# Redistribution of the FFN feature work through the per-step instruction schedule of the pipelined conv-attention and MoE-FFN kernel

A Trainium2 kernel in raw Bass, reviewed for correctness before it was run.

## The reference

~~~python
import numpy as np
import jax
import jax.numpy as jnp
def _softmax(x, axis=-1):
    return jax.nn.softmax(x, axis=axis)
def _gelu(x):
    return jax.nn.gelu(x, approximate=True)
def _silu(x):
    return jax.nn.silu(x)
def _sigmoid(x):
    return jax.nn.sigmoid(x)
def _layernorm(x, axis=-1, eps=1e-05):
    m = jnp.mean(x, axis=axis, keepdims=True)
    v = jnp.var(x, axis=axis, keepdims=True)
    return (x - m) / jnp.sqrt(v + eps)
def _scatter_add(tgt, idx, src, axis=0):
    return tgt.at[idx].add(src)
def _segment_sum(src, seg, n):
    return jax.ops.segment_sum(src, seg, n)
kernel_name = 'mk_metaformer_d1_conv_nchw512_r2_c18b30'
def setup_inputs(seed: int=0):
    np.random.seed(seed)
    _w = jnp.asarray
    def _rec_inputs():
        import jax
        import jax.numpy as jnp
        _gk = jax.random.key(seed)
        x = -0.0003929 + 0.9999 * jax.random.normal(jax.random.fold_in(_gk, 1), (8, 256, 32, 32), jnp.float32)
        return x
    x = _rec_inputs()
    def _L0_conv_setup():
        import jax, jax.numpy as jnp
        import numpy as np
        DIM = 8
        EPS_ATT = 1e-15
        BN_EPS = 1e-05
        def conv2d(x, w, groups=1, padding=0):
            return jax.lax.conv_general_dilated(x, w, window_strides=(1, 1), padding=[(padding, padding), (padding, padding)], dimension_numbers=('NCHW', 'OIHW', 'NCHW'), feature_group_count=groups)
        key = jax.random.key(seed)
        ks = jax.random.split(key, 8)
        B, C, H, W = (8, 256, 32, 32)
        TD = 256
        s = lambda k, shape, fan: jax.random.normal(k, shape, jnp.float32) * (1.0 / np.sqrt(fan))
        return {'x': jax.random.normal(ks[0], (B, C, H, W), jnp.float32), 'qkv_w': s(ks[1], (3 * TD, C, 1, 1), C), 'agg_dw_w': s(ks[2], (3 * TD, 1, 5, 5), 25), 'agg_pw_w': s(ks[3], (3 * TD, 3 * TD // (3 * 32), 1, 1), 8), 'proj_w': s(ks[4], (C, 2 * TD, 1, 1), 2 * TD), 'bn_gamma': jnp.ones((C,), jnp.float32), 'bn_beta': jnp.zeros((C,), jnp.float32), 'bn_mean': jax.random.normal(ks[5], (C,), jnp.float32) * 0.1, 'bn_var': jax.random.uniform(ks[6], (C,), jnp.float32, 0.5, 1.5)}
    _L0_conv_all = _L0_conv_setup()
    _L0_conv_in = {k: v for k, v in _L0_conv_all.items() if k in ('qkv_w', 'agg_dw_w', 'agg_pw_w', 'proj_w', 'bn_gamma', 'bn_beta', 'bn_mean', 'bn_var')}
    del _L0_conv_all
    def _L0_ffn_setup():
        import jax, jax.numpy as jnp
        import numpy as np
        N_CONST = 6
        PARTITIONS_OF_6 = [(6,), (5, 1), (4, 2), (4, 1, 1), (3, 3), (3, 2, 1), (3, 1, 1, 1), (2, 2, 2), (2, 2, 1, 1), (2, 1, 1, 1, 1), (1, 1, 1, 1, 1, 1)]
        N_EXPERTS = 6
        TOP_K = 2
        def _partition_weights():
            w = np.zeros((len(PARTITIONS_OF_6), N_EXPERTS), dtype=np.float32)
            for i, partition in enumerate(PARTITIONS_OF_6):
                for j, part in enumerate(partition):
                    if j < N_EXPERTS:
                        w[i, j] = part / N_CONST
            return jnp.asarray(w)
        key = jax.random.key(seed)
        ks = jax.random.split(key, 6)
        B, S, D, F, E, P = (32, 1024, 256, 341, 6, 11)
        scale_in = 1.0 / np.sqrt(D)
        scale_hid = 1.0 / np.sqrt(F)
        return {'x': jax.random.normal(ks[0], (B, S, D), dtype=jnp.float32), 'router_w': jax.random.normal(ks[1], (P, D), dtype=jnp.float32) * scale_in, 'W1': jax.random.normal(ks[2], (E, D, F), dtype=jnp.float32) * scale_in, 'b1': jax.random.normal(ks[3], (E, F), dtype=jnp.float32) * 0.01, 'W2': jax.random.normal(ks[4], (E, F, D), dtype=jnp.float32) * scale_hid, 'b2': jax.random.normal(ks[5], (E, D), dtype=jnp.float32) * 0.01}
    _L0_ffn_all = _L0_ffn_setup()
    _L0_ffn_in = {k: v for k, v in _L0_ffn_all.items() if k in ('router_w', 'W1', 'b1', 'W2', 'b2')}
    del _L0_ffn_all
    return {'x': x, 'L0_conv_qkv_w': _L0_conv_in['qkv_w'], 'L0_conv_agg_dw_w': _L0_conv_in['agg_dw_w'], 'L0_conv_agg_pw_w': _L0_conv_in['agg_pw_w'], 'L0_conv_proj_w': _L0_conv_in['proj_w'], 'L0_conv_bn_gamma': _L0_conv_in['bn_gamma'], 'L0_conv_bn_beta': _L0_conv_in['bn_beta'], 'L0_conv_bn_mean': _L0_conv_in['bn_mean'], 'L0_conv_bn_var': _L0_conv_in['bn_var'], 'L0_ffn_router_w': _L0_ffn_in['router_w'], 'L0_ffn_W1': _L0_ffn_in['W1'], 'L0_ffn_b1': _L0_ffn_in['b1'], 'L0_ffn_W2': _L0_ffn_in['W2'], 'L0_ffn_b2': _L0_ffn_in['b2']}
def reference(x, L0_conv_qkv_w, L0_conv_agg_dw_w, L0_conv_agg_pw_w, L0_conv_proj_w, L0_conv_bn_gamma, L0_conv_bn_beta, L0_conv_bn_mean, L0_conv_bn_var, L0_ffn_router_w, L0_ffn_W1, L0_ffn_b1, L0_ffn_W2, L0_ffn_b2):
    import jax
    import jax.numpy as jnp
    def _L0_conv_ref(x, qkv_w, agg_dw_w, agg_pw_w, proj_w, bn_gamma, bn_beta, bn_mean, bn_var):
        import jax, jax.numpy as jnp
        import numpy as np
        DIM = 8
        EPS_ATT = 1e-15
        BN_EPS = 1e-05
        def conv2d(x, w, groups=1, padding=0):
            return jax.lax.conv_general_dilated(x, w, window_strides=(1, 1), padding=[(padding, padding), (padding, padding)], dimension_numbers=('NCHW', 'OIHW', 'NCHW'), feature_group_count=groups)
        B, _, H, W = x.shape
        qkv = conv2d(x, qkv_w)
        dw_groups = agg_dw_w.shape[0]
        pw_groups = qkv.shape[1] // agg_pw_w.shape[1]
        agg = conv2d(qkv, agg_dw_w, groups=dw_groups, padding=2)
        agg = conv2d(agg, agg_pw_w, groups=pw_groups)
        ms = jnp.concatenate([qkv, agg], axis=1)
        n_h = ms.shape[1] // (3 * DIM)
        t = ms.reshape(B, n_h, 3 * DIM, H * W).transpose(0, 1, 3, 2)
        q = jax.nn.relu(t[..., :DIM])
        k = jax.nn.relu(t[..., DIM:2 * DIM])
        v = t[..., 2 * DIM:]
        v = jnp.concatenate([v, jnp.ones(v.shape[:-1] + (1,), v.dtype)], axis=-1)
        kv = jnp.einsum('bhnd,bhne->bhde', k, v)
        out = jnp.einsum('bhnd,bhde->bhne', q, kv)
        out = out[..., :-1] / (out[..., -1:] + EPS_ATT)
        out = out.transpose(0, 1, 3, 2).reshape(B, n_h * DIM, H, W)
        out = conv2d(out, proj_w)
        inv = jax.lax.rsqrt(bn_var + BN_EPS) * bn_gamma
        out = out * inv[:, None, None] + (bn_beta - bn_mean * inv)[:, None, None]
        return out
    def _L0_ffn_ref(x, router_w, W1, b1, W2, b2):
        import jax, jax.numpy as jnp
        import numpy as np
        N_CONST = 6
        PARTITIONS_OF_6 = [(6,), (5, 1), (4, 2), (4, 1, 1), (3, 3), (3, 2, 1), (3, 1, 1, 1), (2, 2, 2), (2, 2, 1, 1), (2, 1, 1, 1, 1), (1, 1, 1, 1, 1, 1)]
        N_EXPERTS = 6
        TOP_K = 2
        def _partition_weights():
            w = np.zeros((len(PARTITIONS_OF_6), N_EXPERTS), dtype=np.float32)
            for i, partition in enumerate(PARTITIONS_OF_6):
                for j, part in enumerate(partition):
                    if j < N_EXPERTS:
                        w[i, j] = part / N_CONST
            return jnp.asarray(w)
        pw = _partition_weights()
        token_repr = x.mean(axis=1)
        logits = token_repr @ router_w.T
        probs = jax.nn.softmax(logits, axis=-1)
        topk_vals, topk_idx = jax.lax.top_k(probs, TOP_K)
        topk_vals = topk_vals / topk_vals.sum(axis=-1, keepdims=True)
        expert_weights = jnp.einsum('bk,bke->be', topk_vals, pw[topk_idx])
        expert_weights = jnp.where(expert_weights > 1e-06, expert_weights, 0.0)
        h = jax.nn.gelu(jnp.einsum('bsd,edf->ebsf', x, W1) + b1[:, None, None, :], approximate=False)
        out_e = jnp.einsum('ebsf,efd->ebsd', h, W2) + b2[:, None, None, :]
        return jnp.einsum('be,ebsd->bsd', expert_weights, out_e)
    def _gn(v, G=32, eps=1e-05):
        B_, C_, H_, W_ = v.shape
        g = v.reshape(B_, G, C_ // G, H_, W_)
        m = jnp.mean(g, axis=(2, 3, 4), keepdims=True)
        s = jnp.var(g, axis=(2, 3, 4), keepdims=True)
        return ((g - m) / jnp.sqrt(s + eps)).reshape(v.shape)
    def _ln_c(v, eps=1e-06):
        m = jnp.mean(v, axis=1, keepdims=True)
        s = jnp.var(v, axis=1, keepdims=True)
        return (v - m) / jnp.sqrt(s + eps)
    def _ln_t(v, eps=1e-05):
        m = jnp.mean(v, axis=-1, keepdims=True)
        s = jnp.var(v, axis=-1, keepdims=True)
        return (v - m) / jnp.sqrt(s + eps)
    def _to_tokens(v):
        B_, C_, H_, W_ = v.shape
        return v.reshape(B_, C_, H_ * W_).transpose(0, 2, 1)
    def _from_tokens(t, like):
        B_, C_, H_, W_ = like.shape
        return t.transpose(0, 2, 1).reshape(B_, C_, H_, W_)
    x = x + _L0_conv_ref(_ln_c(x), L0_conv_qkv_w, L0_conv_agg_dw_w, L0_conv_agg_pw_w, L0_conv_proj_w, L0_conv_bn_gamma, L0_conv_bn_beta, L0_conv_bn_mean, L0_conv_bn_var)
    t = _to_tokens(x)
    t = t + _L0_ffn_ref(_ln_t(t), L0_ffn_router_w, L0_ffn_W1, L0_ffn_b1, L0_ffn_W2, L0_ffn_b2)
    x = _from_tokens(t, x)
    return x
_drawn_inputs = setup_inputs
def setup_inputs(seed=0):
    import zlib
    import numpy as np
    out = dict(_drawn_inputs(seed))
    spreads = {'L0_conv_bn_gamma': (1.0, 0.6), 'L0_conv_bn_beta': (0.0, 0.1)}
    factors = {'L0_conv_bn_var': 17.264, 'L0_ffn_b1': 8.0, 'L0_ffn_b2': 8.0, 'L0_conv_agg_pw_w': 2.971}
    for name, (base, spread) in spreads.items():
        noise = np.random.default_rng([zlib.crc32(name.encode()), seed]).standard_normal(out[name].shape)
        drawn = base * np.exp(spread * noise) if base else spread * noise
        out[name] = jnp.asarray(drawn.astype(out[name].dtype))
    for name, factor in factors.items():
        out[name] = (out[name] * factor).astype(out[name].dtype)
    return out
~~~

## The kernel before

This version passed the check below.

Parts that the change does not touch are left out, as marked.

~~~python
import numpy as np
from contextlib import ExitStack
import concourse.bass as bass
from concourse import mybir
F32 = mybir.dt.float32
F16 = mybir.dt.float16
U32 = mybir.dt.uint32
ALU = mybir.AluOpType
ACT = mybir.ActivationFunctionType
AX_X = mybir.AxisListType.X
P = 128
B, C, HH, WW = 8, 256, 32, 32
T = HH * WW
CT = C // P
QKV = 3 * C
QT = QKV // P
DIM = 8
TAPS = 5
E, F = 6, 341
FT = (E * F + P - 1) // P
NP_ = 11
CH = 512
NCH = T // CH
TT = T // P
HG = P // DIM
RD = P + HG
WB = 2
GB = 4
LAG = 3
X_SCALE, W_SCALE, G_SCALE = 256.0, 64.0, 16.0
EARLY = 12
LN_C_EPS, LN_T_EPS, ATT_EPS, BN_EPS = 1e-6, 1e-5, 1e-15, 1e-5
CENTER = (TAPS // 2) * TAPS + TAPS // 2
LAST_TAP = CENTER + 1
BASE_TAPS = [CENTER + TAPS, CENTER - TAPS, CENTER - 1, CENTER + 2 * TAPS, CENTER - 2 * TAPS, CENTER - 2,
             CENTER + TAPS + 1, CENTER - TAPS - 1]
def base_taps(first, m):
    return (0 if m < 2 else len(BASE_TAPS)) if first else 3
def tap_order(first, pair):
    skip = BASE_TAPS[:base_taps(first, 2 * pair)] + [CENTER, LAST_TAP]
    return [CENTER] + [t for t in range(TAPS * TAPS) if t not in skip] + [LAST_TAP, None]
def tap_ops(first, pair):
    return sum(2 * len(tap_order(first, p)) for p in range(pair))
def schedule(a, d, c, f):
    o = []
    first_f = EARLY if f and not d and c else 0
    last_f = EARLY if f and d and not a else 0
    features = [(0, n) for n in range(first_f, NCH * FT)] if f else []
    features += [(1, n) for n in range(last_f)]
    todo = list(features)
    def second(k):
        e, n = features[k]
        o.append(("second", n, e))
        if n % FT == FT - 1:
            o.append(("final", n // FT))
    def ffn(k):
        for _ in range(k):
            if todo:
                k = len(features) - len(todo)
                e, n = todo.pop(0)
                o.append(("ffn", n, e))
                if k > 0:
                    o.append(("gsplit", features[k - 1][1], features[k - 1][0]))
                if k >= LAG:
                    second(k - LAG)
    def with_base(items):
        for item in items:
            o.append(item)
            o.extend(waiting[:at_a_time])
            del waiting[:at_a_time]
    def qkv(m):
        with_base(("qkv", m, ch) for ch in range(NCH))
    def agg(*ms):
        o.extend(("agg", m, ch) for m in ms for ch in range(NCH))
    first = d and not c
    waiting = [("base", 1, m, i) for m in range(2, QT) for i in range(base_taps(first, m))] if d else []
    at_a_time = 6 if first else 1
    def spread_out(items, every):
        for n, item in enumerate(items):
            o.append(item)
            if n % every == every - 1:
                ffn(1)
    if d:
        qkv(4)
        qkv(5)
    if a:
        o.extend([("squares", 0), ("sums", 0)])
    if a and not d:
        o.append(("weights", 0))
    if c:
        agg(4, 5)
        ffn(1)
        at_a_time = 2
        with_base([("kv", 1, 0), ("kv", 1, 1)])
        at_a_time = 1
        o.append(("mask", 1))
    if a:
        o.append(("stats", 0, 0))
    ffn(1)
    if a:
        o.extend([("stats", 0, 1), ("rnorm", 0)])
    if c:
        spread_out([("att", 1, t) for t in range(TT)], 2)
        o.append(("scale", 1))
    ffn(2)
    if a:
        o.extend([("rbc", 0, ch) for ch in range(NCH)] + [("apply", 0)])
    if a and not d:
        o.append(("weights", 1))
    if c:
        o.extend(("back", 1, ch, g) for ch in range(NCH) for g in range(2))
    ffn(1)
    if a:
        o.extend([("high", 0), ("low", 0)])
    if c:
        with_base(("proj", ch, m) for ch in range(NCH) for m in range(CT))
    ffn(1)
    if d:
        o.append(("relu_q",))
        spread_out([("tok", t) for t in range(2)], 2)
    if c:
        o.extend([("squares", 1), ("sums", 1)])
    if d:
        spread_out([("tok", t) for t in range(2, TT)], 2)
        with_base([("kv", 0, 0), ("kv", 0, 1)])
        o.append(("mask", 0))
    if c:
        o.extend([("stats", 1, 0), ("rnorm", 1)])
    ffn(1)
    if d:
        spread_out([("att", 0, t) for t in range(TT)], 2)
        o.append(("scale", 0))
    if c:
        o.extend([("rbc", 1, ch) for ch in range(NCH)] + [("apply", 1)])
    ffn(2)
    if d:
        o.extend(("back", 0, ch, g) for ch in range(NCH) for g in range(2))
    if c:
        o.extend([("high", 1), ("usum",), ("low", 1)])
    if a:
        qkv(0)
        qkv(1)
    if c:
        o.append(("logits",))
    ffn(1)
    o.extend(waiting)
    if d:
        agg(0, 1)
    waiting = [("base", 0, m, i) for m in range(2) for i in range(base_taps(not d, m))] if a else []
    ffn(2)
    if a:
        qkv(2)
    if d:
        with_base(("agg", m, ch) for m in (2, 3) for ch in range(NCH))
    o.extend(waiting)
    if c and not a:
        o.append(("exp",))
    ffn(len(todo))
    if f:
        o.append(("gsplit", features[-1][1], features[-1][0]))
        second(len(features) - LAG)
    for ch in range(NCH):
        if a:
            o.append(("qkv", 3, ch))
        if f:
            second(len(features) - LAG + 1 + ch)
    if c and a:
        o.append(("exp",))
    return o
BANKED = ("qkv", "agg", "kv", "stats", "rbc", "att", "back", "proj", "tok", "logits", "ffn")
def fills(order):
    return {it: n for n, it in enumerate([it for it in order if it[0] in BANKED])}
def past(s, k):
    return not isinstance(s, int) or s >= k
def build(nc, x, w_qkv, w_dw, w_pw, w_proj, bn, bn_rows, w_router, w1, b1, w2, b2, parts, out):
    with ExitStack() as ctx:
        def sb(name, shape, dt=F32):
            return ctx.enter_context(nc.sbuf_tensor(name, shape, dt))
        def sem(name):
            return ctx.enter_context(nc.semaphore(name))
        wqh, wql = (sb(n, [P, CT, QKV], F16) for n in ("wqh", "wql"))
        w1h, w1l = (sb(n, [P, CT, FT * P], F16) for n in ("w1h", "w1l"))
        w2h, w2l = (sb(n, [P, FT, C], F16) for n in ("w2h", "w2l"))
        wp = sb("wp", [P, 2 * CT, C])
        pw = sb("pw", [P, QT, P])
        dww = sb("dww", [P, QT, TAPS * TAPS])
        b1s = sb("b1s", [P, FT])
        b2s = sb("b2s", [P, CT, E])
        rws = sb("rws", [P, CT, NP_])
        pws = sb("pws", [P, FT + E, NP_])
        bnc = sb("bnc", [P, 4, CT])
        ident = sb("ident", [P, P])
        blk = sb("blk", [P, P])
        hm = sb("hm", [P, HG])
        mean_w = sb("mean_w", [P, P])
        spread = sb("spread", [P, P])
        iota11 = sb("iota11", [P, NP_])
        pbias = sb("pbias", [P, CT])
        xa = sb("xa", [P, CT, T])
        nrm = sb("nrm", [P, CT, T])
        xh, xl = (sb(n, [P, CT, T], F16) for n in ("xh", "xl"))
        yrs = [sb(f"yr{i}", [P, CT, T]) for i in range(2)]
        ths, tls = ([sb(f"{n}{i}", [P, CT, T], F16) for i in range(2)] for n in ("th", "tl"))
        rb = sb("rb", [P, T])
        qkvs = sb("qkvs", [P, QT, T])
        dwo = sb("dwo", [P, QT, T])
        qr = sb("qr", [P, 2, T])
        kt = sb("kt", [P, TT, 2, P])
        vt = sb("vt", [P, TT, 2, P + 2])
        ac = sb("ac", [P, 2, T])
        kvr = sb("kvr", [P, 2, P + 1])
        kvm = sb("kvm", [P, 2, RD])
        tapb = sb("tapb", [P, 2, T])
        den = sb("den", [P, TT, 2, HG])
        sum_b = sb("sum_b", [P, 2, CH])
        hb = sb("hb", [P, GB, CH])
        gh, gl = (sb(n, [P, GB, CH], F16) for n in ("gh", "gl"))
        st = [sb(f"st{i}", [P, 2, TT]) for i in range(2)]
        sv = [sb(f"sv{i}", [P, 4, TT]) for i in range(2)]
        mhalf = sb("mhalf", [P, TT])
        us = sb("us", [P, CT])
        lg = sb("lg", [P, 16])
        mx = sb("mx", [P, 8])
        ix = sb("ix", [P, 8], U32)
        rt = sb("rt", [P, 16])
        ex = sb("ex", [P, 16])
        wsel = sb("wsel", [P, 2, NP_])
        ewt = sb("ewt", [P, FT + E, NP_])
        ewr = sb("ewr", [P, FT + E])
        ews = [sb(f"ew{i}", [P, FT + E]) for i in range(2)]
        obt = sb("obt", [P, CT, E])
        ewg = [sb(f"ewg{i}", [P, FT + E]) for i in range(2)]
        obs = [sb(f"ob{i}", [P, CT]) for i in range(2)]
        w1r = dwo[:, 0:4, :].rearrange("p (k a) n -> p k (a n)", k=CT)
        wqr = dwo[:, 4:6, :].rearrange("p a n -> p (a n)")[:, 0:CT * QKV].rearrange("p (k n) -> p k n", k=CT)
        w2r = [yr[:].rearrange("p a (t n) -> p (a t) n", n=C) for yr in yrs]
        bnr = qr[:, :, 0:C]
        dacc = ctx.enter_context(nc.psum_tensor("dacc", [P, 2, T], F32))
        acc = ctx.enter_context(nc.psum_tensor("acc", [P, CT, CH], F32))
        wbk = [ctx.enter_context(nc.psum_tensor(f"wbk{i}", [P, CH], F32)) for i in range(WB)]
        wq_loaded = sem("wq_loaded")
        w1_loaded = sem("w1_loaded")
        bn_loaded = sem("bn_loaded")
        w_loaded = sem("w_loaded")
        x_loaded = sem("x_loaded")
        yr_loaded = sem("yr_loaded")
        w2_loaded = sem("w2_loaded")
        out_stored = sem("out_stored")
        mean_made = sem("mean_made")
        consts_made = sem("consts_made")
        setup_pool = sem("setup_pool")
        q_means = sem("q_means")
        w1_means = sem("w1_means")
        q_centred = sem("q_centred")
        w1_centred = sem("w1_centred")
        q_high = sem("q_high")
        w_high = sem("w_high")
        q_split = sem("q_split")
        weights_ready = sem("weights_ready")
        bn_root = sem("bn_root")
        setup_dve = sem("setup_dve")
        bank_filled = sem("bank_filled")
        bank_drained = sem("bank_drained")
        squared = [sem(f"squared{i}") for i in range(2)]
        summed = [sem(f"summed{i}") for i in range(2)]
        ln_chain = [sem(f"ln_chain{i}") for i in range(2)]
        diag_made = [sem(f"diag_made{i}") for i in range(2)]
        normed = [sem(f"normed{i}") for i in range(2)]
        high_made = [sem(f"high_made{i}") for i in range(2)]
        low_made = [sem(f"low_made{i}") for i in range(2)]
        taps = sem("taps")
        tap_scaled = sem("tap_scaled")
        tap_added = sem("tap_added")
        kvm_made = [sem(f"kvm_made{i}") for i in range(2)]
        rden_made = [sem(f"rden_made{i}") for i in range(2)]
        att_scaled = [sem(f"att_scaled{i}") for i in range(2)]
        q_relued = sem("q_relued")
        y_made = sem("y_made")
        u_made = sem("u_made")
        max_made = sem("max_made")
        exp_made = sem("exp_made")
        route = sem("route")
        g_high = sem("g_high")
        g_scaled = sem("g_scaled")
        g_low = sem("g_low")
        summed_up = sem("summed_up")
        acc_drained = sem("acc_drained")
        out_made = sem("out_made")
        ew_chain = sem("ew_chain")
        pool_gate = sem("pool_gate")
        dve_gate = sem("dve_gate")
        SEED = 4
        NB = CT * NCH
        ROUTE = 13
        block = ctx.enter_context(nc.Block())
        KINDS = [(1, 0, 0, 0), (1, 1, 0, 0), (1, 1, 1, 0), (1, 1, 1, 1), (0, 1, 1, 1), (0, 0, 1, 1), (0, 0, 0, 1)]
        FULL = KINDS[3]
        ORD = {k: schedule(*k) for k in KINDS}
        FIL = {k: fills(o) for k, o in ORD.items()}
        NF = {k: len(f) for k, f in FIL.items()}
        assert all(n % WB == 0 for n in NF.values()) and B % 2 == 0
        def tail(kind, s, it):
            before = FULL if kind == FULL and past(s, 4) else KINDS[KINDS.index(kind) - 1]
            return NF[before] - (FIL[before][it] + 1)
        def is_first(j):
            return isinstance(j, int) and j == 0
        def taps_done(j, pair):
            if is_first(j):
                return tap_ops(True, pair)
            return j * tap_ops(False, QT // 2) + (tap_ops(True, QT // 2) - tap_ops(False, QT // 2)
                                                  + tap_ops(False, pair))
        def base_done(j, m):
            def before(first, m):
                return sum(base_taps(first, i) for i in range(m))
            if is_first(j):
                return before(True, m)
            return j * before(False, QT) + (before(True, QT) - before(False, QT) + before(False, m))
        def drained_qkv(kind, s, base, d, m):
            if d == 1 and m < 4:
                return base - tail(kind, s, ("qkv", m, NCH - 1))
            return base + (FIL[kind]["qkv", m, NCH - 1] + 1)
        def clip(tap):
            dy, dx = tap // TAPS - TAPS // 2, tap % TAPS - TAPS // 2
            oy, iy, ny = max(0, -dy), max(0, dy), HH - abs(dy)
            ox, ix, nx = max(0, -dx), max(0, dx), WW - abs(dx)
            return (slice(oy, oy + ny), slice(ox, ox + nx)), (slice(iy, iy + ny), slice(ix, ix + nx))
        def final_first(kind):
            o = ORD[kind]
            return kind[3] and o.index(("final", 0)) < o.index(("proj", 0, 0))
        def run_steps(eng, step, peeled=4):
            base = 0
            for s in range(peeled):
                step(KINDS[min(s, 3)], s, s % 2, base)
                base += NF[KINDS[min(s, 3)]]
            pairs = (B - 4) // 2
            with eng.Fori(0, pairs) as it:
                step(FULL, it * 2 + peeled, peeled % 2, it * (2 * NF[FULL]) + base)
                step(FULL, it * 2 + (peeled + 1), 1 - peeled % 2, it * (2 * NF[FULL]) + (base + NF[FULL]))
            base += 2 * pairs * NF[FULL]
# ... lines 340 to 384 left out
        def _(pe):
# ... lines 386 to 402 left out
            def step(kind, s, par, base):
# ... lines 404 to 408 left out
                for it in ORD[kind]:
# ... lines 410 to 426 left out
                    elif what == "agg":
# ... lines 428 to 434 left out
                        else:
                            for i in range(CH // P):
                                o = c * CH + i * P
                                last = nc.tensor.matmul(b[:, i * P:(i + 1) * P], dwo[:, m, o:o + P], pw[:, m, :],
                                                        start=True, stop=True)
                    elif what == "tok":
                        t = it[1]
                        if t == 0:
# ... lines 443 to 446 left out
                    elif what == "kv":
                        h, g = it[1:]
                        if g == 0:
                            src = ("agg", 5, NCH - 1) if h else ("tok", TT - 1)
                            pe.wait_ge(bank_drained, base + (FIL[kind][src] + 1))
                        for t in range(TT):
                            last = nc.tensor.matmul(b[:, 0:P + 1], kt[:, t, g, :], vt[:, t, g, 0:P + 1],
                                                    start=(t == 0), stop=(t == TT - 1))
                    elif what == "att":
                        h, t = it[1:]
                        if t == 0:
# ... lines 458 to 478 left out
                    elif what == "stats":
# ... lines 480 to 482 left out
                        for q in src:
                            pe.wait_ge(summed[L], jj * 2 + (q + 1))
                            data = rb[:, :] if q == 0 else nrm[:, 0, :]
                            for t in range(TT):
                                last = nc.tensor.matmul(b[:, q * TT + t:q * TT + t + 1], data[:, t * P:(t + 1) * P],
                                                        mean_w[:, 0:1], start=True, stop=True)
                    elif what == "rbc":
# ... lines 490 to 493 left out
                    elif what == "logits":
                        pe.wait_ge(u_made, j * 2 + 2)
                        for k in range(CT):
                            last = nc.tensor.matmul(b[:, 0:NP_], us[:, k:k + 1].to_broadcast([P, P]), rws[:, k, :],
                                                    start=(k == 0), stop=(k == CT - 1))
                    elif what == "ffn":
                        f, e = it[1:]
                        c, t = f // FT, f % FT
# ... lines 502 to 526 left out
        def _(act):
            act.wait_ge(consts_made, 1)
            act.sem_inc(acc_drained, SEED)
            def step(kind, s, par, base):
# ... lines 531 to 536 left out
                for it in ORD[kind]:
# ... lines 538 to 570 left out
                    if what == "high":
                        L = it[1]
# ... lines 573 to 577 left out
                    if what == "gsplit":
                        f, e = it[1:]
                        if f == 0:
                            act.wait_ge(route, (jf + e) * ROUTE + ROUTE)
                        act.wait_ge(bank_drained, base + (FIL[kind]["ffn", f, e] + 1))
                        w = ewg[1 - par if e == 0 else par][:, f % FT:f % FT + 1]
                        nc.scalar.activation(gh[:, f % GB, :], hb[:, f % GB, :], ACT.Copy, scale=w).then_inc(g_high, 1)
                        continue
                    if what == "squares":
                        L = it[1]
# ... lines 588 to 596 left out
                    if what == "relu_q":
                        for g in range(2):
                            nc.scalar.activation(qr[:, g, :], qkvs[:, g, :], ACT.Relu).then_inc(q_relued, 1)
                        continue
                    if what == "usum":
                        for m in range(CT):
                            act.wait_ge(normed[1], j * 2 + 2)
# ... lines 604 to 641 left out
                    elif what == "agg":
# ... lines 643 to 649 left out
                        else:
                            last = nc.scalar.activation(vt[:, tl, m - 4, 0:P], bt, ACT.Copy)
                    elif what == "tok":
                        t = it[1]
                        bt = b[:].rearrange("p (a g n) -> p a g n", a=2, g=2)
                        nc.scalar.activation(kt[:, t, :, :], bt[:, 0], ACT.Relu)
                        last = nc.scalar.activation(vt[:, t, :, 0:P], bt[:, 1], ACT.Copy)
                    elif what == "kv":
                        last = nc.scalar.activation(kvr[:, it[2], :], b[:, 0:P + 1], ACT.Copy)
                    elif what == "att":
                        t = it[2]
                        bt = b[:, 0:2 * RD].rearrange("p (g n) -> p g n", g=2)
# ... lines 662 to 673 left out
                    elif what == "stats":
                        L, i = it[1:]
                        if L == 0:
                            last = nc.scalar.activation(st[0][:, i, :], b[:, i * TT:(i + 1) * TT], ACT.Copy)
                        else:
                            last = nc.scalar.activation(st[1][:].rearrange("p a b -> p (a b)"), b[:, 0:2 * TT], ACT.Copy)
                    elif what == "rbc":
                        L, c = it[1:]
                        last = nc.scalar.activation(rb[:, c * CH:(c + 1) * CH], b[:], ACT.Copy)
                    elif what == "logits":
                        last = nc.scalar.activation(lg[:, 0:NP_], b[:, 0:NP_], ACT.Copy)
                    elif what == "ffn":
                        f = it[1]
                        last = nc.scalar.activation(hb[:, f % GB, :], b[:], ACT.Gelu, bias=b1s[:, f % FT:f % FT + 1],
# ... lines 688 to 691 left out
        def _(pool):
# ... lines 693 to 725 left out
            def norm_scale(L, jj, eps, kind, base):
# ... lines 727 to 738 left out
                nc.gpsimd.tensor_tensor(rb[:].rearrange("p (t n) -> p t n", n=P),
                                        ident[:].unsqueeze(1).to_broadcast([P, TT, P]),
                                        sv[L][:, 3, :].unsqueeze(2).to_broadcast([P, TT, P]),
                                        ALU.mult).then_inc(diag_made[L], 1)
            def norm_apply(L, src, kind, base):
# ... lines 744 to 753 left out
            def scale_att(h, jj):
                for c in range(NCH):
# ... lines 756 to 759 left out
                    nc.gpsimd.tensor_tensor(v, v, r, ALU.mult).then_inc(att_scaled[h], 1)
            def lows(L, jj, high, low):
                for m in range(CT):
                    pool.wait_ge(high_made[L], jj * 2 + (m + 1))
                    nc.gpsimd.tensor_tensor(low[:, m, :], nrm[:, m, :], high[:, m, :], ALU.subtract
                                            ).then_inc(low_made[L], 1)
            def step(kind, s, par, base):
                j = s - 2
                jf = s - 3
                for it in ORD[kind]:
# ... lines 770 to 786 left out
                    elif what == "low":
                        L = it[1]
# ... lines 789 to 791 left out
                    elif what == "apply":
                        L = it[1]
# ... lines 794 to 822 left out
        def _(dve):
# ... lines 824 to 866 left out
            def rden_task(h, c, j, par, kind, base):
                dve.wait_ge(bank_drained, base + (FIL[kind]["att", h, (c + 1) * (CH // P) - 1] + 1))
                tl = slice(c * (CH // P), (c + 1) * (CH // P))
                nc.vector.reciprocal(den[:, tl], den[:, tl]).then_inc(rden_made[h], 1)
# ... lines 871 to 915 left out
            DIVIDE = {44: (2, 1, 0), 47: (2, 1, 1), 104: (1, 0, 0), 107: (1, 0, 1)}
            CARRIED = {8: "max", 16: "route"}
            OWN = {128: "max", 136: "route"}
# ... lines 919 to 987 left out
def kernel(x, L0_conv_qkv_w, L0_conv_agg_dw_w, L0_conv_agg_pw_w, L0_conv_proj_w, L0_conv_bn_gamma, L0_conv_bn_beta,
# ... lines 989 to 1019 left out
    args = [nc.dram_tensor(n, a.shape, F32, kind="ExternalInput").ap() for n, a in arrays.items()]
    out = nc.dram_tensor("out", (B, C, T), F32, kind="ExternalOutput").ap()
# ... lines 1022 to 1025 left out
~~~

## The change

Each pipeline step interleaves four stages of different samples, and `schedule` decides where the FFN's 128-wide feature tiles go between the attention matmuls. The change spreads them more densely: one tile after every `att` and `tok` item instead of after every second one. Several single `ffn(1)` calls also move, so that TensorE has work while LayerNorm and attention chains wait on other engines. `usum` moves behind `low` and one more feature tile.

~~~diff
--- before.py
+++ after.py
@@ -82,15 +82,15 @@
                 ffn(1)
     if d:
         qkv(4)
         qkv(5)
+    ffn(1)
     if a:
         o.extend([("squares", 0), ("sums", 0)])
     if a and not d:
         o.append(("weights", 0))
     if c:
         agg(4, 5)
-        ffn(1)
         at_a_time = 2
         with_base([("kv", 1, 0), ("kv", 1, 1)])
         at_a_time = 1
         o.append(("mask", 1))
@@ -99,45 +99,47 @@
     ffn(1)
     if a:
         o.extend([("stats", 0, 1), ("rnorm", 0)])
     if c:
-        spread_out([("att", 1, t) for t in range(TT)], 2)
+        spread_out([("att", 1, t) for t in range(TT)], 1)
         o.append(("scale", 1))
-    ffn(2)
+    ffn(1)
     if a:
         o.extend([("rbc", 0, ch) for ch in range(NCH)] + [("apply", 0)])
     if a and not d:
         o.append(("weights", 1))
+    ffn(1)
     if c:
         o.extend(("back", 1, ch, g) for ch in range(NCH) for g in range(2))
-    ffn(1)
     if a:
         o.extend([("high", 0), ("low", 0)])
     if c:
         with_base(("proj", ch, m) for ch in range(NCH) for m in range(CT))
-    ffn(1)
     if d:
         o.append(("relu_q",))
-        spread_out([("tok", t) for t in range(2)], 2)
+        spread_out([("tok", t) for t in range(2)], 1)
     if c:
         o.extend([("squares", 1), ("sums", 1)])
     if d:
-        spread_out([("tok", t) for t in range(2, TT)], 2)
+        spread_out([("tok", t) for t in range(2, TT)], 1)
         with_base([("kv", 0, 0), ("kv", 0, 1)])
         o.append(("mask", 0))
     if c:
         o.extend([("stats", 1, 0), ("rnorm", 1)])
     ffn(1)
     if d:
-        spread_out([("att", 0, t) for t in range(TT)], 2)
+        spread_out([("att", 0, t) for t in range(TT)], 1)
         o.append(("scale", 0))
     if c:
         o.extend([("rbc", 1, ch) for ch in range(NCH)] + [("apply", 1)])
     ffn(2)
     if d:
         o.extend(("back", 0, ch, g) for ch in range(NCH) for g in range(2))
     if c:
-        o.extend([("high", 1), ("usum",), ("low", 1)])
+        o.extend([("high", 1), ("low", 1)])
+    ffn(1)
+    if c:
+        o.append(("usum",))
     if a:
         qkv(0)
         qkv(1)
     if c:
~~~

## The check

The check is the build for the chip, then a run in the instruction-level simulator with its race detector on. The run must end, and the outputs must be finite and agree with the reference within bounds. The ways it can end:

A. it passes
B. a data race: two accesses to the same memory (SBUF, PSUM or DRAM) that nothing orders, a PSUM bank conflict among them
C. a semaphore race: a wait that different increments can meet, or an increment or clear that is not ordered with a wait and can change what the wait sees
D. deadlock or hang: instructions wait on each other for ever, whether the build finds the cycle, the simulator stops, or the run times out
E. NaN or inf turns up in an output or on the way
F. wrong values: finite, but they differ from the reference by more than the check allows
G. a read of memory that was never written or still holds another tile's data, or an access out of bounds
H. the build refuses the kernel: no space, an operand or instruction that the hardware rules do not allow, or a check of the builder such as low-precision accumulation
I. the chip stops the program with an error

## The review, before the run

All visible engines but DVE walk `ORD[kind]` in list order. DVE follows its own tap order, with tasks at fixed tap indices. A reorder is therefore safe only if no engine waits on something that depends on its own later items.

**Counts.** The set of items per kind is unchanged, so `NF` and its evenness assert hold. `FIL` and `tail` are recomputed from the new order. The final `ffn(len(todo))` still drains whatever is left.

**FULL (1,1,1,1), 32 features.**
- Pops by position: 1 before `squares`, 2 after `stats`, 10 after `att 1`, 12 before `back`, 14 and 20 in `tok`, 21 after `rnorm`, 29 after `att 0`, 31 after `apply`, 32 before `usum`. Later `ffn` calls do nothing.
- `("gsplit", 0, 0)` comes with the second pop, after `("stats", 0, 0)`, as before. Its route is the carried one at DVE index 16, fed by the previous step's `exp`. Safe.
- `final 0` comes with pop 19, after `proj` both before and after the change, so `final_first` is unchanged.

**(0,0,1,1), 20 features, all e=0.** `final 0` comes with pop 7, still ahead of `proj`. Its `gsplit` needs only the route of an earlier sample. Safe.

**Buffers.**
- `hb`, `gh` and `gl` rotate by `f % GB`. The `ffn`, `gsplit`, `second` distance (`LAG`) is unchanged.
- `usum` still waits on `normed[1]`. On ScalarE it stays behind `high` and ahead of the next step's `squares`. `logits` still waits on `u_made`.
- The exact waits of some Pool and ScalarE items are not shown, so a small race risk remains.
- No shape, dtype or arithmetic changes.

**(0,1,1,1), the least trusted place.** Here `last_f = EARLY`, so `features` holds 32 e=0 tiles followed by 12 e=1 tiles of the sample whose attention finishes in this same step. Those need that sample's routing, which needs its `exp`. In this kind `exp` is emitted late: `if c and not a: o.append(("exp",))`, after `agg` 2 and 3 and just before `ffn(len(todo))`.

Before the change, 24 features were popped ahead of `exp`: 1, 2, 6, 8, 9, 10, 11, 14, 15, 19, 21, 22, 24. All were e=0, so every e=1 tile followed `exp`.

After the change:
- Pop 32 is the call before `usum`. It takes the last e=0 tile.
- Pop 33 is the unchanged `ffn(1)` after `logits`. It takes `features[32] = (1, 0)`.
- Pops 34 and 35 are the `ffn(2)` after `agg(0, 1)`. Pop 34 emits `("ffn", 1, 1)` and then `("gsplit", 0, 1)`.
- Only later come `agg` 2 and 3 and then `("exp",)`.

On ScalarE, `gsplit` with f == 0 executes `act.wait_ge(route, (jf + e) * ROUTE + ROUTE)`. This kind runs at s = 8, so jf = 5 and the wait is for 6·13 + 13 = 91. Samples 0 to 5 contribute 78. The last 13 belong to sample 6, whose routing is DVE's `OWN` task at tap index 136.

The reference takes top-2 softmax weights, so that task must use `exp_made`. ScalarE produces it at `("exp",)`, behind the blocked `gsplit` in its own in-order stream.

The cycle is: ScalarE `gsplit(0,1)` waits for `route`, DVE route waits for `exp_made`, and ScalarE `exp` waits behind `gsplit`. TensorE stops soon after for lack of `gh` and drained banks. Nothing breaks the cycle, because the wait is for the full count of 13. The simulator should run steps 0 to 7 normally and stop at step 8.

The DVE route body and the ScalarE `exp` body are not shown. Routing weights cannot exist without the exponentials, and `exp` is an item of the same list.

Chances: A 4%, B 2%, C 1%, D 90%, E 0.5%, F 1%, G 0.5%, H 0.5%, I 0.5%.

Forecast: D

## The result

The version deadlocked.

~~~text
DeadlockException: Deadlock detected!
simulate(): machine quiescent with 52 timeline(s) still parked — deadlock:
  core 0 I-10621: parked on SemWait { wait: SyncWait { sync_type: semaphore, id: 152, ant_name: Some("g_high"), wait_mode: sem_ge_imm, wait_value: Some(193), wait_reg: None }, receive_overhead_ns: 8 }
  core 0 I-13557: parked on SemWait { wait: SyncWait { sync_type: semaphore, id: 150, ant_name: Some("exp_made"), wait_mode: sem_ge_imm, wait_value: Some(14), wait_reg: None }, receive_overhead_ns: 7 }
  core 0 I-13559: parked on DeviceAcquire { device: Engine { engine: DVE, component: WAIT_STAGE }, role: OTHER, parts: DeviceParts { mask: 65535, mode: 0 } }
  core 0 I-13560: parked on DeviceAcquire { device: Engine { engine: DVE, component: WAIT_STAGE }, role: OTHER, parts: DeviceParts { mask: 65535, mode: 0 } }
  core 0 I-13562: parked on DeviceAcquire { device: Engine { engine: DVE, component: WAIT_STAGE }, role: OTHER, parts: DeviceParts { mask: 65535, mode: 0 } }
  core 0 I-13564: parked on DeviceAcquire { device: Engine { engine: DVE, component: WAIT_STAGE }, role: OTHER, parts: DeviceParts { mask: 65535, mode: 0 } }
  core 0 I-13566: parked on DeviceAcquire { device: Engine { engine: DVE, component: WAIT_STAGE }, role: OTHER, parts: DeviceParts { mask: 65535, mode: 0 } }
  core 0 I-13567: parked on DeviceAcquire { device: Engine { engine: DVE, component: WAIT_STAGE }, role: OTHER, parts: DeviceParts { mask: 65535, mode: 0 } }
  core 0 I-13569: parked on DeviceAcquire { device: Engine { engine: DVE, component: WAIT_STAGE }, role: OTHER, parts: DeviceParts { mask: 65535, mode: 0 } }
  core 0 I-13571: parked on DeviceAcquire { device: Engine { engine: DVE, component: WAIT_STAGE }, role: OTHER, parts: DeviceParts { mask: 65535, mode: 0 } }
  core 0 I-13579: parked on DeviceAcquire { device: Engine { engine: DVE, component: ISSUE_QUEUE }, role: OTHER, parts: DeviceParts { mask: 65535, mode: 0 } }
  core 0 I-195: parked on SemWait { wait: SyncWait { sync_type: semaphore, id: 157, ant_name: Some("out_made"), wait_mode: sem_ge_imm, wait_value: Some(28), wait_reg: None }, receive_overhead_ns: 0 }
  core 0 I-4845: parked on DeviceAcquire { device: Engine { engine: PE, component: WAIT_STAGE }, role: OTHER, parts: DeviceParts { mask: 65535, mode: 0 } }
  core 0 I-4845: parked on SemWait { wait: SyncWait { sync_type: semaphore, id: 122, ant_name: Some("bank_drained"), wait_mode: sem_ge_imm, wait_value: Some(741), wait_reg: None }, receive_overhead_ns: 29 }
  core 0 I-4846: parked 
~~~

## The repair

A later version passed the same check. Against the failing version:

~~~diff
--- before.py
+++ after.py
@@ -22,19 +22,19 @@
 CH = 512
 NCH = T // CH
 TT = T // P
 HG = P // DIM
 RD = P + HG
 WB = 2
 GB = 4
 LAG = 3
 X_SCALE, W_SCALE, G_SCALE = 256.0, 64.0, 16.0
-EARLY = 12
+EARLY = 0
 LN_C_EPS, LN_T_EPS, ATT_EPS, BN_EPS = 1e-6, 1e-5, 1e-15, 1e-5
 CENTER = (TAPS // 2) * TAPS + TAPS // 2
 LAST_TAP = CENTER + 1
 BASE_TAPS = [CENTER + TAPS, CENTER - TAPS, CENTER - 1, CENTER + 2 * TAPS, CENTER - 2 * TAPS, CENTER - 2,
              CENTER + TAPS + 1, CENTER - TAPS - 1]
 def base_taps(first, m):
     return (0 if m < 2 else len(BASE_TAPS)) if first else 3
 def tap_order(first, pair):
     skip = BASE_TAPS[:base_taps(first, 2 * pair)] + [CENTER, LAST_TAP]
~~~

## Why

**The fault.** `schedule` may give step 8 twelve FFN tiles of a sample whose routing is computed in that same step. `last_f = EARLY if f and d and not a else 0` makes this true only for kind (0,1,1,1). Its `features` are 32 tiles with e=0 followed by 12 with e=1. The first split of an e=1 tile waits for that sample's full routing:

`act.wait_ge(route, (jf + e) * ROUTE + ROUTE)`

In this kind the exponentials that the routing needs are appended late: `if c and not a: o.append(("exp",))`, just before `ffn(len(todo))`. So `("gsplit", 0, 1)` must follow `("exp",)` in the list. Nothing in `schedule` enforces that order; only the number of tiles popped earlier does.

**Pops ahead of `exp`.** `("gsplit", 0, 1)` is appended with pop 34, so at most 33 pops may precede `exp`.
- Before the change: 12 pops from direct `ffn` calls and 12 from the four `spread_out(..., 2)` calls, 24 in all.
- After it: 11 from direct calls and 24 from `spread_out(..., 1)`, 35 in all. Pops 34 and 35 are the `ffn(2)` after `agg(0, 1)`.

**Code order.** On ScalarE, `("gsplit", 0, 1)` now stands before `("exp",)`. It waits for `route` to reach (5+1)·13+13 = 91. The routing task on DVE waits for `exp_made`, and ScalarE would raise that only at the later `("exp",)`. Each waits for the other.

**The message agrees in three numbers.**
- `exp_made` at 14: at most eight samples exist, so each must contribute more than one. Two per sample (the body is not shown) would make 14 the completion of sample 6, the one finishing attention in step 8. The neighbouring parked instructions name DVE.
- `g_high` at 193: each sample has NCH·FT = 32 splits. Samples 0 to 5 give 192, so 193 is the first split of sample 6, the blocked one.
- `bank_drained` at 741: the fills before step 8 are 12+46+72+5·104 = 650. Counting the new order from zero, `("ffn", 1, 1)` is fill 89. ScalarE drains it, reaching 740, and then blocks in `gsplit`. With WB = 2, TensorE can fill 90 and 91 but needs 741 for fill 92, `("agg", 2, 1)`.

The printed part of the list shows no wait on `route`. That ScalarE is parked there follows from the code and these counts.

**The repair.** The whole change is `EARLY = 0`. `last_f` becomes 0, so no e=1 tile exists and no split waits for routing whose `exp` comes in its own step. In step 8 the only `gsplit` with f == 0 is e=0. It waits for 5·13+13 = 78, the routing of sample 5, whose `exp` was in an earlier step. Sample 6's tiles all run in step 9, after its `exp`.

This cures the deadlock by removing the dependence, not by hiding it. The reordering itself stays in place, so it passes the check without the early tiles. `first_f` also becomes 0, so kind (0,0,1,1) takes back tiles 0 to 11. That half keeps the tile count whole and does not itself break the cycle.

The price is the overlap that the early tiles gave; no timing is shown. Keeping `EARLY` at 12 and holding the pops ahead of `exp` to 33 or fewer should also break this cycle (not run).

**Not settled.** The bodies of the routing task and of `exp` are left out. Which engine holds the `g_high` wait is not printed, and the `out_made` wait at 28 cannot be fully placed from the code shown.

## On a chip

The same cycle would hang a chip (not run there): ScalarE and DVE each execute their own instruction stream in order, and this `route` wait can never be met. The Trainium skill's "Debugging Trainium Hangs" names an unsatisfiable set of semaphore waits as a cause of hangs; one such as this would be expected to end in an execution timeout.

## The review in hindsight

The review forecast D and named a cycle that the printed waits fit. The deciding step was to count pops separately for kind (0,1,1,1) instead of stopping at FULL. It put 24 tiles ahead of `exp` before the change. Afterwards, "Pop 34 emits `("ffn", 1, 1)` and then `("gsplit", 0, 1)`" ahead of `("exp",)`. Putting s = 8 into the `route` wait then gave 91 against 78. The printed waits for `exp_made` at 14 and `g_high` at 193 both fall on sample 6, as that reasoning requires.

One detail is off. The review wrote "TensorE stops soon after for lack of `gh` and drained banks". By the list, the first `second` item that uses sample 6's `gh` comes with pop 36, after `exp`. TensorE therefore stops first at fill 92, `("agg", 2, 1)`, on `bank_drained` alone, which is the 741 in the message. This does not affect the forecast.

## What to carry to other kernels

When one list orders the work of several in-order engines, moving filler work can carry an item ahead of the producer it depends on, even if no wait or semaphore count is edited. Count the filler items ahead of each producer for every variant of the list, the pipeline's drain steps included: here the run stopped in the only kind with `last_f` above 0. An order that holds only because few enough items are popped early should be enforced or asserted in the scheduler.
